# A change to a kernel

A Trainium2 kernel in raw Bass. Each change is traced through the code before it is run; then its result is given, and at the end why.

## The inputs

From the reference program:

~~~python
kernel_name = 'mk_adj_preln_d1_adj_256_38f256'
_drawn_inputs = setup_inputs
def setup_inputs(seed: int = 0):
    np.random.seed(seed)
    _w = jnp.asarray
    def _rec_inputs():
        import jax
        import jax.numpy as jnp
        _gk = jax.random.key(seed)
        x = -0.0005207 + 1.001 * jax.random.normal(jax.random.fold_in(_gk, 1), (8192, 256), jnp.float32)
        _w = (1.0 + jnp.arange(8192, dtype=jnp.float32)) ** -0.5
        _w = _w / _w.mean()
        _pij = jnp.clip(0.000488281 * _w[:, None] * _w[None, :], 0.0, 1.0)
        _a = jax.random.uniform(jax.random.fold_in(_gk, 2), (8192, 8192)) < _pij
        _a = jnp.logical_or(_a, jnp.eye(8192, dtype=bool))
        _af = _a.astype(jnp.float32)
        adj = _af
        return x, adj
    x, adj = _rec_inputs()
    def _L0_gnn_setup():
        import jax, jax.numpy as jnp
        import numpy as np
        N = 8192
        F = 256
        NEG_INF = -9000000000000000.0
        ALPHA = 0.2
        THRESH = 1e-06
        key = jax.random.key(seed)
        k1, k2, k3, k4 = jax.random.split(key, 4)
        x = jax.random.normal(k1, (N, F), jnp.float32)
        h0 = jax.random.normal(k2, (N, F), jnp.float32)
        limit = float(np.sqrt(6.0 / (2 * F + 1)) * 1.414)
        a = jax.random.uniform(k3, (2 * F, 1), jnp.float32, -limit, limit)
        temp = jnp.zeros((5,), jnp.float32)
        adj = jax.random.bernoulli(k4, 0.005, (N, N)).astype(jnp.float32)
        adj = jnp.maximum(adj, jnp.eye(N, dtype=jnp.float32))
        return {'x': x, 'h0': h0, 'a': a, 'temp': temp, 'adj': adj, 'l': 1}
    _L0_gnn_all = _L0_gnn_setup()
    _L0_gnn_in = {k: v for k, v in _L0_gnn_all.items() if k in ('h0', 'a', 'temp', )}
    del _L0_gnn_all
    return {
        "x": x,
        "adj": adj,
        "L0_gnn_h0": _L0_gnn_in["h0"],
        "L0_gnn_a": _L0_gnn_in["a"],
        "L0_gnn_temp": _L0_gnn_in["temp"],
    }
def setup_inputs(seed=0):
    import zlib
    import numpy as np
    out = dict(_drawn_inputs(seed))
    spreads = {'L0_gnn_temp': (0.0, 0.8)}
    factors = {}
    for name, (base, spread) in spreads.items():
        noise = np.random.default_rng([zlib.crc32(name.encode()), seed]).standard_normal(out[name].shape)
        drawn = base * np.exp(spread * noise) if base else spread * noise
        out[name] = jnp.asarray(drawn.astype(out[name].dtype))
    for name, factor in factors.items():
        out[name] = (out[name] * factor).astype(out[name].dtype)
    return out
~~~

## The kernel

This version passes the check below. Parts that the changes do not touch are left out, as marked.

~~~python
import concourse.bass as bass
from concourse import mybir
from contextlib import ExitStack
fp32 = mybir.dt.float32
i32 = mybir.dt.int32
bf16 = mybir.dt.bfloat16
ALU = mybir.AluOpType
ACT = mybir.ActivationFunctionType
AX = mybir.AxisListType
def adj_preln_kernel(nc, x, adj, h0, a, temp, out):
    N, F = x.shape
    P = 128
    NT = N // P
    AUG = F + 8
    COL_F2, COL_F1 = F, F + 1
    GT = 8
    HALF = N // 2
    NG = NT // GT
# ... lines 19 to 22 left out
    KR = 16
# ... lines 24 to 26 left out
    RING = 4
    FW = 512
    NB = N // FW
# ... lines 30 to 33 left out
    NEG = 9.0e15
    ALPHA = 0.2
    THRESH = 1e-6
    EPS = 1e-5
    ctx = ExitStack()
    with ctx:
        def sb(name, shape, dt=fp32):
            return ctx.enter_context(nc.sbuf_tensor(name, shape, dt))
        def pb(name, shape, dt=fp32):
            return ctx.enter_context(nc.psum_tensor(name, shape, dt))
        def sem(name):
            return ctx.enter_context(nc.semaphore(name))
        haug_d = nc.dram_tensor("haug_d", (N, AUG), fp32).ap()
        feat_d = nc.dram_tensor("feat_d", (N, F), fp32).ap()
        f2_d = nc.dram_tensor("f2_d", (NT, P), fp32).ap()
        pt_d = nc.dram_tensor("pt_d", (NT, P, N), fp32).ap()
        ident = sb("ident", [P, P])
        zeros = sb("zeros", [P, P])
        a_row = sb("a_row", [P, 2 * F])
        temp_b = sb("temp_b", [P, 5])
        coe = sb("coe", [P, 5])
        one_m = sb("one_m", [P, 5])
        one_c0 = sb("one_c0", [P, 2])
        F1 = sb("F1", [P, NT])
        F2 = sb("F2", [P, NT])
        INVZ = sb("INVZ", [P, NT])
        ROWS = sb("ROWS", [P, NT])
# ... lines 61 to 65 left out
        SW = sb("SW", [P, NT])
        SELF = sb("SELF", [P, NT])
        SELF2 = sb("SELF2", [P, NT])
        SSELF = sb("SSELF", [P, NT])
        DROP = sb("DROP", [P, NT])
        SDG = sb("SDG", [P, 2, P], bf16)
        PLACE = sb("PLACE", [P, 2 * FW - P], bf16)
        OFFS = sb("OFFS", [1, NT], i32)
        ZQ = sb("ZQ", [P, NT, 2])
        CTL = sb("CTL", [1, NT, 2], i32)
        ARR = sb("ARR", [1, NT], i32)
        kcc = sb("kcc", [1, 2])
        FLG = sb("FLG", [1, NT])
        LIST = sb("LIST", [1, NT], i32)
        COUNT = sb("COUNT", [1, 1], i32)
        R = sb("R", [P, 6 * CW + 2 * CB * AUG + AUG])
        W2 = sb("W2", [P, 2, N])
        X = R[:, 0:2 * GT * F].rearrange("p (u b f) -> p u b f", u=2, b=GT)
        HO = 2 * GT * F
        H = R[:, HO:HO + 2 * GT * AUG].rearrange("p (u b f) -> p u b f", u=2, b=GT)
        SC = R[:, 0:2 * CW].rearrange("p (u c) -> p u c", u=2)
        PC = R[:, 2 * CW:4 * CW].rearrange("p (u c) -> p u c", u=2)
        PT = R[:, 4 * CW:6 * CW].rearrange("p (u c) -> p u c", u=2)
        HB = R[:, 6 * CW:6 * CW + 2 * CB * AUG].rearrange("p (u b f) -> p u b f", u=2, b=CB)
        FB = R[:, 6 * CW:6 * CW + 2 * CB * F].rearrange("p (u b f) -> p u b f", u=2, b=CB)
# ... lines 91 to 102 left out
        SG = sb("SG", [P, 2, N], bf16)
        FOLD = sb("FOLD", [P, NB, P], bf16)
# ... lines 105 to 110 left out
        ABOVE = sb("ABOVE", [P, 1])
        DEG = sb("DEG", [P, 2, 2])
# ... lines 113 to 125 left out
        DG = sb("DG", [P, 2, KR, P])
# ... lines 127 to 149 left out
        XHO = sb("XHO", [P, 3, 2, F])
        XTS, H0S, OTS = (XHO[:, i] for i in range(3))
        KB = XHO[:, 0:2].rearrange("p a b f -> p a (b f)")
        COLS = XHO[:, 2].rearrange("p a f -> p (a f)")[:, 0:FW // 2].bitcast(bf16)
# ... lines 154 to 161 left out
        back = sb("back", [1, NT])
        ONE_R = sb("ONE_R", [1, NT])
# ... lines 164 to 171 stand in the diff
        Qc = sb("Qc", [P, 2 * CP])
        T0 = sb("T0", [P, F])
        XT, H0T, OT, FT, T2 = XTS[:, 0], H0S[:, 0], OTS[:, 0], FTS[:, 0], FTS[:, 1]
        TP = [pb(f"TP{u}", [P, CW]) for u in range(2)]
        ACCS = [pb(f"ACC{u}", [P, 2 * F])[:, 0:F] for u in range(2)]
        ACC = ACCS[0]
        MISC = pb("MISC", [P, 4 * P])
        MOV = pb("MOV", [P, 4 * P])
        SUMS, SPR = TP[0][:, FW:FW + 2 * KC], TP[1][:, FW:FW + K + 2]
        SPW = MISC[:, 0:K]
        KP = [TP[u][:, 0:FW] for u in range(2)]
        class Steps:
            def __init__(self, eng, s, base, per):
                self.eng, self.s, self.base, self.per, self.k = eng, s, base, per, 0
            def mark(self, ins):
                self.k += 1
                ins.then_inc(self.s, 1)
            def need(self):
                self.eng.wait_ge(self.s, self.base + self.k)
            def __call__(self, ins):
                self.mark(ins)
                self.need()
            def end(self):
                assert self.k == self.per, self.k
        consts_loaded = sem("consts_loaded")
        ident_made = sem("ident_made")
        exp_made = sem("exp_made")
        x_loaded = [sem(f"x_loaded{u}") for u in range(2)]
        x_free = [sem(f"x_free{u}") for u in range(2)]
        var_ready = sem("var_ready")
        sqrt_made = sem("sqrt_made")
        norm_ready = sem("norm_ready")
        h_made = sem("h_made")
        h_done = [sem(f"h_done{u}") for u in range(2)]
        h_stored = [sem(f"h_stored{u}") for u in range(2)]
        h_free = [sem(f"h_free{u}") for u in range(2)]
# ... lines 208 to 220 stand in the diff
            @block.sync
            def _(sp):
# ... lines 223 to 238 stand in the diff
                nc.gpsimd.memset(H[:, :, :, F + 2:AUG], 0.0).then_inc(pads_set, 1)
                nc.gpsimd.memset(R[:, HO + 2 * GT * AUG:], 0.0)
                nc.gpsimd.memset(ONES_K[:], 1.0)
                nc.gpsimd.memset(ABOVE[:], -2.0 ** -27)
                nc.gpsimd.iota(KB[:, 0], pattern=[[1, FW]], base=-FW // 2, channel_multiplier=0, allow_small_or_imprecise_dtypes=True)
# ... lines 244 to 256 left out
                nc.gpsimd.iota(OFFS[:].rearrange("one (g s) -> one g s", s=FW // P), pattern=[[0, NT * P // FW], [-P, FW // P]], base=FW - P, channel_multiplier=0).then_inc(tri_set, 1)
                pool.wait_ge(tri_set, 1)
# ... lines 259 to 262 left out
                nc.gpsimd.memset(ident[:], 0.0).then_inc(ident_made, 1)
                pool.wait_ge(ident_made, 1)
                nc.gpsimd.affine_select(out=ident[:], in_=ident[:], compare_op=ALU.not_equal, fill=1.0, base=0,
                                        pattern=[[-1, P]], channel_multiplier=1).then_inc(ident_made, 1)
                for u in range(2):
                    pool.sem_inc(h_free[u], 1)
                with pool.Fori(0, NG // 2) as q:
                    for u in range(2):
                        pool.wait_ge(h_done[u], q + 1)
                        pool.dma_start(haug_g[bass.ds(2 * q + u, 1)].rearrange("g p b f -> (g p) b f"), H[:, u]).then_inc(h_stored[u], 16)
                    for u in range(2):
                        pool.wait_ge(h_stored[u], 16 * q + 16)
                        pool.sem_inc(h_free[u], 1)
            @block.scalar
            def _(act):
                act.wait_ge(consts_loaded, 32)
# ... lines 279 to 361 stand in the diff
            step(nc.vector.tensor_scalar(t, hrow, coef, None, ALU.mult))
# ... lines 363 to 374 stand in the diff
        ctl_ready = sem("ctl_ready")
        edges_ready = sem("edges_ready")
# ... lines 377 to 395 left out
        def turns(eng, body, head, stop, last, between=None):
# ... lines 397 to 400 left out
            with eng.Fori(head // 2, stop // 2) as q:
                for u in range(2):
                    body(2 * q + u, q, u, lambda l: True)
            for t in range(stop, last):
# ... lines 405 to 413 stand in the diff
            return eng.value_load(CTL[0:1, bass.ds(t, 1), 1:2].rearrange("a b c -> a (b c)"), min_val=16, max_val=16 * KS1 * NT)
        def gather_slots(pool, t, g, ids, table, w, arrived):
            slots = slots_of(pool, t)
            def one(k):
                with pool.If(slots > k + 1):
# ... lines 419 to 434 stand in the diff
                                    in_offset=bass.IndirectOffsetOnAxis(ap=idt, axis=0),
                                    bounds_check=N - 1, oob_is_err=False).then_inc(arrived, 16)
        def each_slot(eng, t, do):
            slots = slots_of(eng, t)
# ... lines 439 to 454 stand in the diff
            act.drain().then_inc(done, 1)
        def products(pe, t, u, g, rw, done):
# ... lines 457 to 464 stand in the diff
                def body(t, q, u, live):
                    if live(2):
                        ts, qs, us = earlier(t, q, u, 2)
                        at_least(sp, feat_made, ts - 1)
                        sp.dma_start(HTS[:, us], haug_d[bass.ds(ts * P, P), :]).then_inc(own_h_loaded[us], 16)
                    if live(4):
                        ts, qs, us = earlier(t, q, u, 4)
                        sp.wait_ge(feat_made, ts + 1)
                        sp.dma_start(feat_d[bass.ds(ts * P, P), :], FTS[:, us]).then_inc(feat_kept[us], 16)
                    if live(-4):
# ... lines 475 to 495 stand in the diff
                                         accum_out=msm[:, u, 2:3]).then_inc(w_made, 1)
                    act.wait_ge(w_made, t + 1)
                    nc.scalar.activation(WQ[:], WS[:, u], ACT.Square, accum_out=msm[:, u, 3:4])
                    nc.scalar.copy(SW[:, bass.ds(t, 1)], WS[:, u, K:K + 1]).then_inc(sums_ready, 1)
                    diagonals(act, t, u, WS[:, u], diag_ready)
                    nc.scalar.copy(WGT[:, bass.ds(t, 1)].rearrange("p a k -> p (a k)"), WS[:, u, 0:KR])
                    nc.scalar.copy(IDX[:, bass.ds(t, 1)].rearrange("p a k -> p (a k)"), IDS[:, u])
                    nc.scalar.copy(JT[:, bass.ds(t, 1)], IDT[:, u:u + 1])
                    act.wait_ge(sums_ready, t + 1)
                    nc.scalar.copy(ZQ[:, bass.ds(t, 1)].rearrange("p a k -> p (a k)"), msm[:, u, 2:4]).then_inc(lists_kept, 1)
# ... lines 506 to 519 stand in the diff
                        weights(2 * q + u, q, u)
            @block.gpsimd
            def _(pool):
# ... lines 523 to 527 left out
                    pool.sem_inc(tail_begun, 1)
                    gather_tail(pool, G[:, u], IDT[:, u:u + 1], haug_d, AUG, gathered[u])
# ... lines 530 to 547 stand in the diff
                        pe.wait_ge(parts_ready, tb + 1)
# ... lines 549 to 555 stand in the diff
                        pe.wait_ge(diag_ready, tb + 1)
                        pe.wait_ge(rw_ready, tb + 1)
                        products(pe, tb, ub, G[:, ub], RW[:, ub], prod_ready)
                    if live(0):
                        pe.wait_ge(counts_ready, t + 1)
# ... lines 561 to 574 stand in the diff
                IOTAK = IOTAE[:, 0:K]
                ts, tt, stt = nc.vector.tensor_scalar, nc.vector.tensor_tensor, nc.vector.scalar_tensor_tensor
                mx, swap = nc.vector.max, nc.vector.match_replace
                def body(t, q, u, live):
# ... lines 579 to 581 left out
                    kk = K if isinstance(t, int) and t < HEAD else KL
# ... lines 583 to 586 left out
                    col = bass.ds(t, 1)
                    cb, cc = bass.ds(tb, 1), bass.ds(tc, 1)
                    deg, want, empty, n, neq, base, n_all, D, pre, left, end = (cnt[:, i:i + 1] for i in range(11))
# ... lines 590 to 592 left out
                    if on:
                        dve.wait_ge(folded, t + 1)
                        tt(deg, DEG[:, u, 0:1], DEG[:, u, 1:2], ALU.add).then_inc(deg_taken, 1)
                    if on_b:
                        dve.wait_ge(gathered[ub], arrival_of(dve, tb))
                        ts(M24[:], IOTAK, kb, G[:, ub, KR, COL_F2:COL_F2 + 1], ALU.is_equal, ALU.mult)
                        tt(U[:], G[:, ub, 0:KR, COL_F2], MASKD[:, ub], ALU.mult).then_inc(parts_ready, 1)
                    if on:
# ... lines 601 to 604 left out
                        swap(KB[:, 0], FOUND[:, 0:8], KP[u], EMPTY).then_inc(keys_taken[u], 1)
                        dve.wait_ge(keys_taken[u], q + 1)
# ... lines 607 to 707 left out
                    if on_c:
                        C_.need()
                        tt(FTS[:, uc], T0[:], FTS[:, uc], ALU.subtract).then_inc(feat_made, 1)
                    if on:
# ... lines 712 to 724 left out
                        ts(RC[:], NEGD[:], n_all, 0.0, ALU.add, ALU.max).then_inc(counts_ready, 1)
# ... lines 726 to 741 left out
                        stt(RE[:, u], IOTAE[:], end, AGE[:], ALU.is_lt, ALU.mult).then_inc(edges_ready, 1)
# ... lines 743 to 748 left out
                        A_.mark(ts(ROWE[:, col], SPR[:, K:K + 1], 0.0, None, ALU.add))
                        A_.need()
                        A_(stt(JNKV[:], IOTAK, ke, SPR[:, 0:K], ALU.is_equal, ALU.mult, accum_out=VE[:]))
                        ts(IDT[:, u:u + 1], VE[:], OUT, None, ALU.add).then_inc(tail_ready, 1)
                        ts(RT[:, u], IOTA1[:], ROWE[:, col], None, ALU.is_equal)
                        A_.end()
                    if on_b:
                        B_.end()
                    if on_c:
# ... lines 758 to 766 stand in the diff
                for r in range(1, NT // RING):
                    step(tt(lkey[:, 1, RING * r:RING * r + RING], lkey[:, 1, RING * r:RING * r + RING],
                            lkey[:, 1, RING * (r - 1):RING * r], ALU.add))
                nc.vector.tensor_copy(ARR[:], lkey[:, 1])
                step(stt(lkey[:, 0], FLG[:], 0.0, ONE_R[:], ALU.is_gt, ALU.mult, accum_out=ksm[:, 3:4]))
                nc.vector.tensor_copy(COUNT[:], ksm[:, 3:4])
                step(tt(lkey[:, 1], lkey[:, 0], back[:], ALU.mult))
# ... lines 774 to 814 left out
        with nc.Block() as block:
# ... lines 816 to 830 left out
            def _(act):
                act.wait_ge(f2b_loaded, 16)
                act.sem_inc(a_free, 1)
                def body(n):
                    d = tile_of(act, n)
                    with act.Fori(0, CP) as c2:
                        for u in range(2):
                            act.wait_ge(sc_free[u], n * CP + c2 + 1)
                            act.wait_ge(f2b_loaded, 16)
                            nc.scalar.activation(SC[:, u], F2B[:, bass.ds((2 * c2 + u) * CW, CW)], ACT.Identity,
                                                 bias=F1[:, bass.ds(d, 1)]).then_inc(sc_ready[u], 1)
                    act.wait_ge(max_ready, n + 1)
                    with act.Fori(0, CP) as c2:
                        for u in range(2):
                            act.wait_ge(tp_done[u], n * CP + c2 + 1)
                            act.wait_ge(f2b_loaded, 16)
                            nc.scalar.activation(PC[:, u], A[:, bass.ds((2 * c2 + u) * CW, CW)], ACT.Exp,
                                                 bias=dsm[:, 1:2], accum_out=Zc[:, bass.ds(2 * c2 + u, 1)]).then_inc(pc_ready[u], 1)
                            act.wait_ge(pc_ready[u], n * CP + c2 + 1)
                            nc.scalar.activation(SC[:, u], PC[:, u], ACT.Square,
                                                 accum_out=Qc[:, bass.ds(2 * c2 + u, 1)]).then_inc(sq_done[u], 1)
# ... lines 852 to 918 left out
            def _(pe):
# ... lines 920 to 922 left out
                def body(n):
                    pe.wait_ge(acc_free, n + 1)
                    nc.tensor.matmul(ACC, zeros[:], a_row[:, 0:F], start=True, stop=False)
                    with pe.Fori(0, CP) as c2:
                        for u in range(2):
                            cc = n * CP + c2
                            pe.wait_ge(pc_ready[u], cc + 1)
                            for b in range(CB):
                                ins = nc.tensor.transpose(TP[u][:, b * P:(b + 1) * P], PC[:, u, b * P:(b + 1) * P], ident[:])
# ... lines 932 to 934 left out
                            for b in range(CB):
                                ins = nc.tensor.matmul(ACC, PT[:, u, b * P:(b + 1) * P], HB[:, u, b, 0:F], start=False, stop=False)
# ... lines 937 to 939 left out
        def out_steps(step, acc, xr, fr, h0r, invz, rows, s, t, o, products=None):
# ... lines 941 to 950 left out
        coefs_made = sem("coefs_made")
# ... lines 952 to 958 left out
        S0A, S1A = SELF, SELF2
# ... lines 960 to 969 left out
        with nc.Block() as block:
            @block.sync
            def _(sp):
                def body(t, r, v, live):
                    if live(0):
                        sp.wait_ge(out_made, t - 3 + RING)
# ... lines 976 to 978 left out
                    if live(3):
                        ts_, rs, vs = ring_earlier(t, r, v, 3)
                        sp.wait_ge(out_made, ts_ + 1 + RING)
                        sp.dma_start(out[bass.ds(ts_ * P, P), :], OR[:, vs]).then_inc(out_kept[vs], 16)
                ring_turns(sp, body, 1, 3)
                for v in range(RING):
                    sp.wait_ge(out_kept[v], 16 * (NT // RING))
            @block.scalar
            def _(act):
                def body(t, r, v, live):
                    act.wait_ge(staged, t + 1)
                    act.wait_ge(prod2_ready, t - 1 + RING)
# ... lines 991 to 1000 left out
            def _(pe):
                def body(t, r, v, live):
                    pe.wait_ge(diag2_ready, t + 1)
                    pe.wait_ge(out_made, t - 1 + RING)
                    pe.wait_ge(gathered2[v], pe.value_load(ARR[0:1, bass.ds(t, 1)], min_val=16, max_val=16 * KS1 * NT))
                    products(pe, t, v % 2, RINGS[v], RWR[:, v], prod2_ready)
                pe.sem_inc(prod2_ready, RING)
# ... lines 1008 to 1020 stand in the diff
                    nc.vector.tensor_copy(IDR[:, v], IDX[:, bass.ds(t, 1)].rearrange("p a k -> p (a k)"))
                    nc.vector.tensor_copy(IDT[:, v:v + 1], JT[:, bass.ds(t, 1)])
                    nc.vector.tensor_copy(WSR[:, v], WGT[:, bass.ds(t, 1)].rearrange("p a k -> p (a k)")).then_inc(staged, 1)
                def finish(t, r, v):
                    step = Steps(dve, s4_step, t * 2, 2)
                    dve.wait_ge(t2_loaded[v], 48 * r + 48)
                    step(nc.vector.scalar_tensor_tensor(TR[:, v % 2], FR[:, v], S0A[:, bass.ds(t, 1)], XR[:, v], ALU.mult, ALU.add))
                    step.mark(nc.vector.scalar_tensor_tensor(TR[:, v % 2], H0R[:, v], one_c0[:, 1:2], TR[:, v % 2], ALU.mult, ALU.add))
                    at_least(dve, out_kept[v], 16 * r)
                    dve.wait_ge(prod2_ready, t + 1 + RING)
                    step.need()
                    nc.vector.scalar_tensor_tensor(OR[:, v], ACCS[v % 2], S1A[:, bass.ds(t, 1)], TR[:, v % 2], ALU.mult, ALU.add).then_inc(out_made, 1)
                    step.end()
# ... lines 1034 to 1039 stand in the diff
                ring_turns(dve, body, 1, 3)
        p2_loaded = [sem(f"p2_loaded{u}") for u in range(2)]
        p2_used = [sem(f"p2_used{u}") for u in range(2)]
# ... lines 1043 to 1049 left out
        with nc.Block() as block:
# ... lines 1051 to 1065 left out
            def _(pe):
                for u in range(2):
                    pe.sem_inc(p2_used[u], 1)
                def body(n):
                    pe.wait_ge(acc2_free, n + 1)
                    nc.tensor.matmul(ACC, zeros[:], a_row[:, 0:F], start=True, stop=False)
                    with pe.Fori(0, CP) as c2:
                        for u in range(2):
                            cc = n * CP + c2
                            pe.wait_ge(p2_loaded[u], 32 * cc + 32)
                            for b in range(CB):
                                ins = nc.tensor.matmul(ACC, PT[:, u, b * P:(b + 1) * P], FB[:, u, b], start=False, stop=False)
                            ins.then_inc(p2_used[u], 1)
                    nc.tensor.matmul(ACC, zeros[:], a_row[:, 0:F], start=False, stop=True).then_inc(acc2_ready, 1)
# ... lines 1080 to 1125 left out
~~~

## The check

Each version is built for the chip and then run in the instruction-level simulator with its race detector on. The run must end, and the outputs must be finite and agree with the reference within bounds. A version can fail by a data race, a semaphore race, a deadlock, NaN or inf, wrong values, a read of memory that it has not written, or a refusal by the build. The simulator fills memory that was never written with NaN and refuses most reads of bytes that still belong to an earlier tile.

## Change 1, to the kernel above

~~~diff
--- before.py
+++ after.py
@@ -164,8 +164,8 @@
         lkey = sb("lkey", [1, 3, NT])
         st = sb("st", [P, GT, 6])
         mv = sb("mv", [P, 5, GT])
-        sm = sb("sm", [P, 6, GT])
-        jnk = SG[:].rearrange("p u w -> p (u w)")[:, 0:2 * GT * F].rearrange("p (b f) -> p b f", f=F)
+        sm = sb("sm", [P, 2, 6, GT])
+        jnk = DG[:].rearrange("p u k e -> p (u k e)").rearrange("p (b f) -> p b f", f=F)
         f2t = sb("f2t", [NT, P])
         dsm = sb("dsm", [P, 16])
         Zc = sb("Zc", [P, 2 * CP])
@@ -208,13 +208,43 @@
         pads_set = sem("pads_set")
         prep_step = sem("prep_step")
         self_step = sem("self_step")
-        f2_all = sem("f2_all")
         f2_turned = sem("f2_turned")
         f2_copied = sem("f2_copied")
         f2_stored = sem("f2_stored")
         adj_loaded = [[sem(f"adj_loaded{u}{h}") for h in range(2)] for u in range(2)]
         diag_loaded = sem("diag_loaded")
         tri_set = sem("tri_set")
+        fold_set = sem("fold_set")
+        drop_set = sem("drop_set")
+        sg_ready = [[sem(f"sg_ready{u}{h}") for h in range(2)] for u in range(2)]
+        folded = sem("folded")
+        self_ready = sem("self_ready")
+        keys_taken = [sem(f"keys_taken{u}") for u in range(2)]
+        def half(h):
+            return slice(h * HALF, (h + 1) * HALF)
+        def at_least(eng, s, v):
+            if not (isinstance(v, int) and v <= 0):
+                eng.wait_ge(s, v)
+        def load_adj(sp, t, u, h):
+            sp.dma_start(W2[:, u, half(h)], adj[t * P:(t + 1) * P, half(h)]).then_inc(adj_loaded[u][h], 16)
+        def signs(act, t, q, u, h):
+            act.wait_ge(adj_loaded[u][h], 16 * q + 16)
+            nc.scalar.activation(SG[:, u, half(h)], W2[:, u, half(h)], ACT.Sign, scale=2.0 ** 100,
+                                 bias=ABOVE[:], accum_out=DEG[:, u, h:h + 1]).then_inc(sg_ready[u][h], 1)
+            if h == 0:
+                nc.scalar.mul(SDG[:, u], ident[:], DROP[:, bass.ds(t, 1)]).then_inc(self_ready, 1)
+        def fold(pe, t, q, u, b0, b1):
+            if b0 == 0:
+                at_least(pe, keys_taken[u], q)
+                nc.tensor.matmul(KP[u], FOLD[:, 0], COLS[:], start=True, stop=False)
+            for b in range(b0, b1):
+                if b % (NB // 2) == 0:
+                    pe.wait_ge(sg_ready[u][b // (NB // 2)], q + 1)
+                nc.tensor.matmul(KP[u], FOLD[:, b], SG[:, u, b * FW:(b + 1) * FW], start=False, stop=False)
+            if b1 == NB:
+                off = pe.value_load(OFFS[0:1, bass.ds(t, 1)], min_val=0, max_val=FW - P)
+                pe.wait_ge(self_ready, t + 1)
+                nc.tensor.matmul(KP[u], SDG[:, u], PLACE[:, bass.ds(off, FW)], start=False, stop=True).then_inc(folded, 1)
         x_g = x.rearrange("(g b p) f -> g p b f", b=GT, p=P)
         haug_g = haug_d.rearrange("(g b p) f -> g p b f", b=GT, p=P)
         with nc.Block() as block:
@@ -223,16 +253,16 @@
                 sp.dma_start(SELF[:], adj.rearrange("a b -> (a b)")[0:N * N:N + 1].rearrange("(t p) -> p t", p=P), allow_slow_non_contiguous=True).then_inc(diag_loaded, 16)
                 sp.dma_start(a_row[:], a.rearrange("f one -> one f").broadcast_to([P, 2 * F])).then_inc(consts_loaded, 16)
                 sp.dma_start(temp_b[:], temp.rearrange("(one k) -> one k", one=1).broadcast_to([P, 5])).then_inc(consts_loaded, 16)
-                with sp.Fori(0, NG // 2) as q:
-                    for u in range(2):
-                        sp.wait_ge(x_free[u], q + 1)
-                        sp.dma_start(X[:, u], x_g[bass.ds(2 * q + u, 1)].rearrange("g p b f -> (g p) b f")).then_inc(x_loaded[u], 16)
+                for g in range(NG):
+                    sp.wait_ge(x_free[g % 2], g // 2 + 1)
+                    sp.dma_start(X[:, g % 2], x_g[g]).then_inc(x_loaded[g % 2], 16)
+                    if g in (3, 4, 5):
+                        load_adj(sp, (g - 3) // 2, (g - 3) // 2, (g - 3) % 2)
+                load_adj(sp, 1, 1, 1)
                 for u in range(2):
                     for h in range(2):
-                        sp.dma_start(W2[:, u, h * HALF:(h + 1) * HALF], adj[u * P:(u + 1) * P, h * HALF:(h + 1) * HALF]).then_inc(adj_loaded[u][h], 16)
-                sp.wait_ge(f2_copied, 1)
-                sp.dma_start(f2_d, f2t[:]).then_inc(f2_stored, 16)
-                sp.wait_ge(f2_stored, 16)
+                        sp.wait_ge(sg_ready[u][h], 1)
+                        load_adj(sp, 2 + u, u, h)
             @block.gpsimd
             def _(pool):
                 nc.gpsimd.memset(zeros[:], 0.0)
@@ -279,83 +309,101 @@
                 nc.scalar.activation(coe[:], temp_b[:], ACT.Exp, scale=-1.0).then_inc(exp_made, 1)
                 for u in range(2):
                     act.sem_inc(x_free[u], 1)
-                with act.Fori(0, NG // 2) as q:
-                    for u in range(2):
-                        act.wait_ge(var_ready, 2 * q + u + 1)
-                        nc.scalar.activation(sm[:, 1], sm[:, 0], ACT.Sqrt).then_inc(sqrt_made, 1)
-                        act.wait_ge(norm_ready, 2 * q + u + 1)
-                        act.wait_ge(h_free[u], q + 1)
-                        for b in range(GT):
-                            ins = nc.scalar.activation(H[:, u, b, 0:F], X[:, u, b], ACT.Relu,
-                                                       bias=sm[:, 5, b:b + 1], scale=sm[:, 4, b:b + 1])
-                        ins.then_inc(h_made, 1)
-                        act.drain().then_inc(x_free[u], 1)
-                act.wait_ge(f2_turned, 1)
-                nc.scalar.copy(f2t[:], MISC[0:NT, 0:P]).then_inc(f2_copied, 1)
+                for g in range(NG):
+                    u = g % 2
+                    act.wait_ge(var_ready, g + 1)
+                    nc.scalar.activation(sm[:, u, 1], sm[:, u, 0], ACT.Sqrt).then_inc(sqrt_made, 1)
+                    act.wait_ge(norm_ready, g + 1)
+                    act.wait_ge(h_free[u], g // 2 + 1)
+                    for b in range(GT):
+                        ins = nc.scalar.activation(H[:, u, b, 0:F], X[:, u, b], ACT.Relu,
+                                                   bias=sm[:, u, 5, b:b + 1], scale=sm[:, u, 4, b:b + 1])
+                    ins.then_inc(h_made, 1)
+                    act.drain().then_inc(x_free[u], 1)
+                    if g == 4:
+                        act.wait_ge(tri_set, 1)
+                        act.wait_ge(drop_set, 1)
+                    if g >= 4:
+                        signs(act, (g - 4) // 2, 0, (g - 4) // 2, g % 2)
             @block.tensor
             def _(pe):
                 pe.wait_ge(ident_made, 2)
-                pe.wait_ge(f2_all, 1)
-                nc.tensor.transpose(MISC[0:NT, 0:P], F2[:], ident[:]).then_inc(f2_turned, 1)
+                pe.wait_ge(tri_set, 1)
+                pe.wait_ge(fold_set, 1)
+                fold(pe, 0, 0, 0, 0, NB)
+                fold(pe, 1, 0, 1, 0, NB // 2)
             @block.vector
             def _(dve):
-                PER = 9
+                step = Steps(dve, prep_step, 0, 4 + 9 * NG)
+                def stats(g):
+                    u = g % 2
+                    dve.wait_ge(x_loaded[u], 16 * (g // 2) + 16)
+                    for b in range(GT):
+                        ins = nc.vector.bn_stats(st[:, b, :], X[:, u, b])
+                    step(ins)
+                    nc.vector.tensor_tensor(mv[:, 0], st[:, :, 1], st[:, :, 4], ALU.add)
+                    nc.vector.tensor_tensor(mv[:, 1], st[:, :, 1], st[:, :, 4], ALU.subtract)
+                    step(nc.vector.tensor_tensor(mv[:, 2], st[:, :, 2], st[:, :, 5], ALU.add))
+                    nc.vector.tensor_tensor(mv[:, 3], mv[:, 1], mv[:, 1], ALU.mult)
+                    step(nc.vector.tensor_scalar(mv[:, 4], mv[:, 2], 1.0 / F, EPS, ALU.mult, ALU.add))
+                    nc.vector.scalar_tensor_tensor(sm[:, u, 0], mv[:, 3], 0.25, mv[:, 4], ALU.mult,
+                                                   ALU.add).then_inc(var_ready, 1)
+                def norm(g):
+                    u = g % 2
+                    dve.wait_ge(sqrt_made, g + 1)
+                    step(nc.vector.reciprocal(sm[:, u, 2], sm[:, u, 1]))
+                    step(nc.vector.tensor_tensor(sm[:, u, 3], sm[:, u, 2], sm[:, u, 0], ALU.mult))
+                    step(nc.vector.tensor_tensor(sm[:, u, 2], sm[:, u, 3], sm[:, u, 1], ALU.add))
+                    step(nc.vector.reciprocal(sm[:, u, 3], sm[:, u, 2]))
+                    step(nc.vector.tensor_scalar_mul(sm[:, u, 4], sm[:, u, 3], 2.0))
+                    nc.vector.scalar_tensor_tensor(sm[:, u, 5], mv[:, 0], -0.5, sm[:, u, 4], ALU.mult,
+                                                   ALU.mult).then_inc(norm_ready, 1)
+                def dots(g, b0, b1):
+                    u = g % 2
+                    if b0 == 0:
+                        dve.wait_ge(h_made, g + 1)
+                    for b in range(b0, b1):
+                        for k, (col, w) in enumerate(((COL_F1, a_row[:, 0:F]), (COL_F2, a_row[:, F:2 * F]))):
+                            ins = nc.vector.scalar_tensor_tensor(jnk[:, 2 * b + k], H[:, u, b, 0:F], 1.0, w, ALU.mult, ALU.mult,
+                                                                 accum_out=H[:, u, b, col:col + 1])
+                    if b1 == GT:
+                        step(ins)
+                        nc.vector.tensor_copy(F1[:, g * GT:(g + 1) * GT], H[:, u, :, COL_F1])
+                        nc.vector.tensor_copy(F2[:, g * GT:(g + 1) * GT], H[:, u, :, COL_F2]).then_inc(h_done[u], 1)
+                dve.wait_ge(pads_set, 1)
+                stats(0)
+                dve.wait_ge(ident_made, 2)
+                for b in range(NB):
+                    nc.vector.tensor_scalar_mul(FOLD[:, b], ident[:], float(2 ** (b + 8)))
+                nc.vector.tensor_scalar_mul(COLS[:], KB[:, 0], 2.0 ** -8)
+                nc.vector.tensor_scalar_mul(PLACE[:, FW - P:FW], ident[:], 2.0 ** 8).then_inc(fold_set, 1)
+                norm(0)
                 dve.wait_ge(exp_made, 1)
-                step = Steps(dve, prep_step, 0, 4)
                 step(nc.vector.tensor_scalar_add(one_m[:], coe[:], 1.0))
                 step(nc.vector.reciprocal(coe[:], one_m[:]))
                 step(nc.vector.tensor_scalar(one_m[:], coe[:], -1.0, 1.0, ALU.mult, ALU.add))
                 nc.vector.tensor_tensor(one_c0[:, 0:1], one_m[:, 1:2], coe[:, 0:1], ALU.mult)
                 step(nc.vector.tensor_tensor(one_c0[:, 1:2], one_m[:, 1:2], one_m[:, 0:1], ALU.mult))
+                for g in range(NG):
+                    if g + 1 < NG:
+                        stats(g + 1)
+                    dots(g, 0, GT // 2)
+                    if g + 1 < NG:
+                        norm(g + 1)
+                    dots(g, GT // 2, GT)
+                    if g == 0:
+                        own = Steps(dve, self_step, 0, 2)
+                        dve.wait_ge(diag_loaded, 16)
+                        own(nc.vector.tensor_scalar(SELF[:], SELF[:], 0.0, None, ALU.is_gt))
+                        own(nc.vector.tensor_scalar(SELF2[:], SELF[:], 2 * NEG, -NEG, ALU.mult, ALU.add))
+                        nc.vector.tensor_tensor(DROP[:], DROP[:], SELF[:], ALU.mult).then_inc(drop_set, 1)
+                        own.end()
                 step.end()
-                dve.wait_ge(ident_made, 2)
-                for b in range(NB):
-                    nc.vector.tensor_scalar_mul(FOLD[:, b], ident[:], float(2 ** (b + 8)))
-                nc.vector.tensor_scalar_mul(COLS[:], KB[:, 0], 2.0 ** -8)
-                dve.wait_ge(pads_set, 1)
-                nc.vector.tensor_scalar_mul(PLACE[:, FW - P:FW], ident[:], 2.0 ** 8)
-                with dve.Fori(0, NG // 2) as q:
-                    for u in range(2):
-                        step = Steps(dve, prep_step, 4 + (2 * q + u) * PER, PER)
-                        dve.wait_ge(x_loaded[u], 16 * q + 16)
-                        for b in range(GT):
-                            ins = nc.vector.bn_stats(st[:, b, :], X[:, u, b])
-                        step(ins)
-                        nc.vector.tensor_tensor(mv[:, 0], st[:, :, 1], st[:, :, 4], ALU.add)
-                        nc.vector.tensor_tensor(mv[:, 1], st[:, :, 1], st[:, :, 4], ALU.subtract)
-                        step(nc.vector.tensor_tensor(mv[:, 2], st[:, :, 2], st[:, :, 5], ALU.add))
-                        nc.vector.tensor_tensor(mv[:, 3], mv[:, 1], mv[:, 1], ALU.mult)
-                        step(nc.vector.tensor_scalar(mv[:, 4], mv[:, 2], 1.0 / F, EPS, ALU.mult, ALU.add))
-                        nc.vector.scalar_tensor_tensor(sm[:, 0], mv[:, 3], 0.25, mv[:, 4], ALU.mult,
-                                                       ALU.add).then_inc(var_ready, 1)
-                        dve.wait_ge(sqrt_made, 2 * q + u + 1)
-                        step(nc.vector.reciprocal(sm[:, 2], sm[:, 1]))
-                        step(nc.vector.tensor_tensor(sm[:, 3], sm[:, 2], sm[:, 0], ALU.mult))
-                        step(nc.vector.tensor_tensor(sm[:, 2], sm[:, 3], sm[:, 1], ALU.add))
-                        step(nc.vector.reciprocal(sm[:, 3], sm[:, 2]))
-                        step(nc.vector.tensor_scalar_mul(sm[:, 4], sm[:, 3], 2.0))
-                        nc.vector.scalar_tensor_tensor(sm[:, 5], mv[:, 0], -0.5, sm[:, 4], ALU.mult,
-                                                       ALU.mult).then_inc(norm_ready, 1)
-                        dve.wait_ge(h_made, 2 * q + u + 1)
-                        for b in range(GT):
-                            for k, (col, w) in enumerate(((COL_F1, a_row[:, 0:F]), (COL_F2, a_row[:, F:2 * F]))):
-                                ins = nc.vector.scalar_tensor_tensor(jnk[:, 2 * b + k], H[:, u, b, 0:F], 1.0, w, ALU.mult, ALU.mult,
-                                                                     accum_out=H[:, u, b, col:col + 1])
-                        step(ins)
-                        g8 = (2 * q + u) * GT
-                        nc.vector.tensor_copy(F1[:, bass.ds(g8, GT)], H[:, u, :, COL_F1])
-                        nc.vector.tensor_copy(F2[:, bass.ds(g8, GT)], H[:, u, :, COL_F2]).then_inc(h_done[u], 1)
-                        step.end()
-                dve.drain().then_inc(f2_all, 1)
-                dve.wait_ge(diag_loaded, 16)
-                step = Steps(dve, self_step, 0, 6)
-                step.mark(nc.vector.tensor_scalar(SELF[:], SELF[:], 0.0, None, ALU.is_gt))
+                step = Steps(dve, self_step, 2, 3)
                 step(nc.vector.tensor_tensor(SSELF[:], F1[:], F2[:], ALU.add))
                 step(nc.vector.scalar_tensor_tensor(SSELF[:], SSELF[:], ALPHA, SSELF[:], ALU.mult, ALU.max))
-                step(nc.vector.tensor_scalar(SELF2[:], SELF[:], 2 * NEG, -NEG, ALU.mult, ALU.add))
                 step(nc.vector.tensor_tensor(SSELF[:], SSELF[:], SELF2[:], ALU.min))
-                nc.vector.tensor_tensor(DROP[:], DROP[:], SELF[:], ALU.mult)
-                step(nc.vector.tensor_scalar(SELF2[:], SELF[:], 2.0, float(-N), ALU.mult, ALU.add))
+                nc.vector.tensor_scalar(SELF2[:], SELF[:], 2.0, float(-N), ALU.mult, ALU.add)
                 step.end()
         def feat_steps(step, acc, hrow, invz, rows, coef, t, ft):
             step(nc.vector.tensor_tensor(coef, one_m[:, 2:3], rows, ALU.subtract))
@@ -363,12 +411,8 @@
             step(nc.vector.scalar_tensor_tensor(t, acc, invz, t, ALU.mult, ALU.add))
             step(nc.vector.tensor_scalar(ft, t, -THRESH, THRESH, ALU.max, ALU.min))
             return nc.vector.tensor_tensor(ft, t, ft, ALU.subtract)
-        sg_ready = [[sem(f"sg_ready{u}{h}") for h in range(2)] for u in range(2)]
-        folded = sem("folded")
         deg_taken = sem("deg_taken")
         lists_kept = sem("lists_kept")
-        self_ready = sem("self_ready")
-        keys_taken = [sem(f"keys_taken{u}") for u in range(2)]
         own_h_loaded = [sem(f"own_h_loaded{u}") for u in range(2)]
         counts_ready = sem("counts_ready")
         sums_made = sem("sums_made")
@@ -405,9 +449,6 @@
                 body(t, t // 2, t % 2, lambda l: 0 <= t - l < NT)
         def earlier(t, q, u, l):
             return t - l, q - (l + 1 - u) // 2, (u + l) % 2
-        def at_least(eng, s, v):
-            if not (isinstance(v, int) and v <= 0):
-                eng.wait_ge(s, v)
         def slots_of(eng, t):
             return eng.value_load(CTL[0:1, bass.ds(t, 1), 0:1].rearrange("a b c -> a (b c)"), min_val=1, max_val=KS1)
         def arrival_of(eng, t):
@@ -419,16 +460,12 @@
                     pool.indirect_dma_start(out=g[:, k, 0:w], out_offset=None, in_=table,
                                             in_offset=bass.IndirectOffsetOnAxis(ap=ids[:, k:k + 1], axis=0),
                                             bounds_check=N - 1, oob_is_err=False).then_inc(arrived, 16)
-                with pool.Else():
-                    pool.nop()
             def some(k):
                 for i in range(k, k + KG):
                     one(i)
                 if k + KG < KR:
                     with pool.If(slots > k + KG + 1):
                         some(k + KG)
-                    with pool.Else():
-                        pool.nop()
             some(0)
         def gather_tail(pool, g, idt, table, w, arrived):
             pool.indirect_dma_start(out=g[:, KR, 0:w], out_offset=None, in_=table,
@@ -439,16 +476,12 @@
             def one(k):
                 with eng.If(slots > k + 1):
                     do(k)
-                with eng.Else():
-                    eng.nop()
             def some(k):
                 for i in range(k, k + KG):
                     one(i)
                 if k + KG < KR:
                     with eng.If(slots > k + KG + 1):
                         some(k + KG)
-                    with eng.Else():
-                        eng.nop()
             some(0)
         def diagonals(act, t, u, weights, done):
             each_slot(act, t, lambda k: nc.scalar.mul(DG[:, u, k], ident[:], weights[:, k:k + 1]))
@@ -457,8 +490,6 @@
             nc.tensor.matmul(ACCS[u], ZB[:], COLS[:, 0:F], start=True, stop=False)
             each_slot(pe, t, lambda k: nc.tensor.matmul(ACCS[u], DG[:, u, k], g[:, k, 0:F], start=False, stop=False))
             nc.tensor.matmul(ACCS[u], rw, g[:, KR, 0:F], start=False, stop=True).then_inc(done, 1)
-        def half(h):
-            return slice(h * HALF, (h + 1) * HALF)
         with nc.Block() as block:
             @block.sync
             def _(sp):
@@ -475,21 +506,14 @@
                         for h in range(2):
                             sp.wait_ge(sg_ready[u][h], q + 2)
                             sp.dma_start(W2[:, u, half(h)], adj[bass.ds(t * P + 4 * P, P), half(h)]).then_inc(adj_loaded[u][h], 16)
-                for u in range(2):
-                    for h in range(2):
-                        sp.wait_ge(sg_ready[u][h], 1)
-                        sp.dma_start(W2[:, u, half(h)], adj[(2 + u) * P:(3 + u) * P, half(h)]).then_inc(adj_loaded[u][h], 16)
+                sp.wait_ge(f2_copied, 1)
+                sp.dma_start(f2_d, f2t[:]).then_inc(f2_stored, 16)
                 turns(sp, body, 4, NT - 4, NT + 4)
+                sp.wait_ge(f2_stored, 16)
                 for u in range(2):
                     sp.wait_ge(feat_kept[u], 16 * (NT // 2))
             @block.scalar
             def _(act):
-                def signs(t, q, u, h):
-                    act.wait_ge(adj_loaded[u][h], 16 * q + 16)
-                    nc.scalar.activation(SG[:, u, half(h)], W2[:, u, half(h)], ACT.Sign, scale=2.0 ** 100,
-                                         bias=ABOVE[:], accum_out=DEG[:, u, h:h + 1]).then_inc(sg_ready[u][h], 1)
-                    if h == 0:
-                        nc.scalar.mul(SDG[:, u], ident[:], DROP[:, bass.ds(t, 1)]).then_inc(self_ready, 1)
                 def weights(t, q, u):
                     act.wait_ge(top_ready, t + 1)
                     nc.scalar.activation(WS[:, u], SCR[:, u], ACT.Exp, bias=msm[:, u, 1:2],
@@ -506,14 +530,13 @@
                 def body(t, q, u, live):
                     if live(-2):
                         act.wait_ge(deg_taken, t + 1)
-                        signs(t + 2, q + 1, u, 0)
+                        signs(act, t + 2, q + 1, u, 0)
                     if live(2):
                         weights(*earlier(t, q, u, 2))
                     if live(-2):
-                        signs(t + 2, q + 1, u, 1)
-                for u in range(2):
-                    for h in range(2):
-                        signs(u, 0, u, h)
+                        signs(act, t + 2, q + 1, u, 1)
+                act.wait_ge(f2_turned, 1)
+                nc.scalar.copy(f2t[:], MISC[0:NT, 0:P]).then_inc(f2_copied, 1)
                 turns(act, body, 2, NT - 2, NT - 2)
                 with act.Fori(NT // 2 - 2, NT // 2) as q:
                     for u in range(2):
@@ -530,18 +553,6 @@
                 turns(pool, body, 0, NT, NT)
             @block.tensor
             def _(pe):
-                def fold(t, q, u, b0, b1):
-                    if b0 == 0:
-                        at_least(pe, keys_taken[u], q)
-                        nc.tensor.matmul(KP[u], FOLD[:, 0], COLS[:], start=True, stop=False)
-                    for b in range(b0, b1):
-                        if b % (NB // 2) == 0:
-                            pe.wait_ge(sg_ready[u][b // (NB // 2)], q + 1)
-                        nc.tensor.matmul(KP[u], FOLD[:, b], SG[:, u, b * FW:(b + 1) * FW], start=False, stop=False)
-                    if b1 == NB:
-                        off = pe.value_load(OFFS[0:1, bass.ds(t, 1)], min_val=0, max_val=FW - P)
-                        pe.wait_ge(self_ready, t + 1)
-                        nc.tensor.matmul(KP[u], SDG[:, u], PLACE[:, bass.ds(off, FW)], start=False, stop=True).then_inc(folded, 1)
                 def body(t, q, u, live):
                     tb, qb, ub = earlier(t, q, u, 2)
                     if live(2):
@@ -549,7 +560,7 @@
                         nc.tensor.matmul(MOV[:, 0:K], RT[:, ub], M24[:], start=True, stop=False)
                         nc.tensor.matmul(MOV[:, 0:KR], ident[:], U[:], start=False, stop=True).then_inc(moved, 1)
                     if live(-1):
-                        fold(t + 1, q + u, 1 - u, NB // 2, NB)
+                        fold(pe, t + 1, q + u, 1 - u, NB // 2, NB)
                     if live(2):
                         pe.wait_ge(w_made, tb + 1)
                         nc.tensor.matmul(SPW, RE[:, ub], WS[:, ub, 0:K], start=True, stop=True).then_inc(w_spread, 1)
@@ -561,14 +572,13 @@
                         nc.tensor.matmul(SUMS[:, 0:KC], ONESB[:], RC[:], start=True, stop=True)
                         nc.tensor.matmul(SUMS[:, KC:2 * KC], TRI[:], RC[:], start=True, stop=True).then_inc(sums_made, 1)
                         if live(-2):
-                            fold(t + 2, q + 1, u, 0, NB // 4)
+                            fold(pe, t + 2, q + 1, u, 0, NB // 4)
                         pe.wait_ge(edges_ready, t + 1)
                         nc.tensor.matmul(SPR, RE[:, u], ED[:], start=True, stop=True).then_inc(spread, 1)
                         if live(-2):
-                            fold(t + 2, q + 1, u, NB // 4, NB // 2)
+                            fold(pe, t + 2, q + 1, u, NB // 4, NB // 2)
                 pe.sem_inc(prod_ready, 2)
-                fold(0, 0, 0, 0, NB)
-                fold(1, 0, 1, 0, NB // 2)
+                nc.tensor.transpose(MISC[0:NT, 0:P], F2[:], ident[:]).then_inc(f2_turned, 1)
                 turns(pe, body, 2, NT - 2, NT + 2)
             @block.vector
             def _(dve):
@@ -758,9 +768,12 @@
                         C_.end()
                 turns(dve, body, HEAD, NT, NT + 3, lambda: nc.vector.memset(TOPR[:, KL:K], 0.0))
                 list_step = sem("list_step")
-                step = Steps(dve, list_step, 0, 4 + 2 * (NT // 8) + NT // RING)
+                step = Steps(dve, list_step, 0, 7 + 2 * (NT // 8) + NT // RING)
                 dve.wait_ge(lists_kept, NT)
                 nc.vector.reciprocal(INVZ[:], ZQ[:, :, 0])
+                step(ts(lkey[:, 0], FLG[:], -1.0, 1.0, ALU.mult, ALU.add))
+                step(tt(lkey[:, 0], CTL[:, :, 0], lkey[:, 0], ALU.mult))
+                step(ts(CTL[:, :, 0], lkey[:, 0], 1.0, None, ALU.max))
                 step(ts(lkey[:, 1], CTL[:, :, 0], 16.0, None, ALU.mult))
                 step(tt(ROWS[:], ZQ[:, :, 1], INVZ[:], ALU.mult))
                 nc.vector.scalar_tensor_tensor(ROWS[:], ROWS[:], 0.5, INVZ[:], ALU.mult, ALU.mult)
@@ -1008,13 +1021,14 @@
                 ring_turns(pe, body, 0, 0)
             @block.vector
             def _(dve):
-                step = Steps(dve, coefs_made, 0, 5)
-                step(nc.vector.tensor_scalar(S0A[:], ROWS[:], coe[:, 1:2], one_c0[:, 0:1], ALU.mult, ALU.add))
-                step(nc.vector.tensor_scalar(S1A[:], S0A[:], coe[:, 3:4], -1.0, ALU.mult, ALU.mult))
-                step(nc.vector.scalar_tensor_tensor(S1A[:], S1A[:], coe[:, 1:2], INVZ[:], ALU.add, ALU.mult))
-                step(nc.vector.tensor_tensor(SW[:], S1A[:], SW[:], ALU.mult))
-                step(nc.vector.tensor_tensor(S0A[:], S0A[:], SW[:], ALU.add))
-                step.end()
+                def coefs():
+                    step = Steps(dve, coefs_made, 0, 5)
+                    step(nc.vector.tensor_scalar(S0A[:], ROWS[:], coe[:, 1:2], one_c0[:, 0:1], ALU.mult, ALU.add))
+                    step(nc.vector.tensor_scalar(S1A[:], S0A[:], coe[:, 3:4], -1.0, ALU.mult, ALU.mult))
+                    step(nc.vector.scalar_tensor_tensor(S1A[:], S1A[:], coe[:, 1:2], INVZ[:], ALU.add, ALU.mult))
+                    step(nc.vector.tensor_tensor(SW[:], S1A[:], SW[:], ALU.mult))
+                    step(nc.vector.tensor_tensor(S0A[:], S0A[:], SW[:], ALU.add))
+                    step.end()
                 def stage(t, v):
                     dve.wait_ge(prod2_ready, t - 3 + RING)
                     nc.vector.tensor_scalar(RWR[:, v], IOTA1[:], ROWE[:, bass.ds(t, 1)], WE[:, bass.ds(t, 1)], ALU.is_equal, ALU.mult)
@@ -1034,6 +1048,8 @@
                 def body(t, r, v, live):
                     if live(0):
                         stage(t, v)
+                    if isinstance(t, int) and t == 1:
+                        coefs()
                     if live(3):
                         finish(*ring_earlier(t, r, v, 3))
                 dve.sem_inc(out_made, RING)
~~~

### Trace

1. Hunks in order.
- `sm` becomes `[P, 2, 6, GT]`; `jnk` moves from `SG` to `DG`.
- `f2_all` goes; `fold_set` and `drop_set` arrive; `sg_ready`, `folded`, `self_ready`, `keys_taken`, `half`, `at_least`, `load_adj`, `signs` and `fold` are defined earlier.
- SP prep: the loop over groups is unrolled with adjacency loads into `W2` mixed in; the `f2_d` store leaves this block.
- ACT prep: unrolled, and `signs` runs at g = 4..7; the `f2t` copy leaves.
- PE prep: folds of tiles 0 and 1 replace the transpose of `F2`.
- DVE prep: split into `stats`, `norm`, `dots` and pipelined by one group; `DROP` is finished after group 0; the drain on `f2_all` and the sixth self step go.
- Edge block: the Else nops are removed; the first signs and folds are removed; the `F2` transpose (bank of `MISC`), the `f2t` copy and the `f2_d` store are added.
- List section: three steps clamp `CTL[:, :, 0]`, and the total's constant goes from 4 to 7.
- Output block: `coefs()` is called at t == 1.

2. `jnk` size: `DG` has 2*16*128 = 4096 fp32 per partition; 16 rows of F = 256 are also 4096. `SG` is thereby free for `signs`. The printed users of `DG`, `diagonals` and `products`, run in later blocks. This closes.

3. Step counts. `stats` makes 3 calls, `norm` 5 and `dots` 1 (at `b1 == GT`), so 9*8 = 72, plus 4 for the coefficients. `Steps(dve, prep_step, 0, 4 + 9 * NG)` is 76, which agrees. `own` makes 2, and `Steps(dve, self_step, 2, 3)` starts at 2 with three calls, so its waits are for 3, 4 and 5. The list section adds exactly 3 calls. All agree.

4. Does `stats(g+1)` spoil `mv` or `sm` still needed? `norm(g)` ends with a read of `mv[:, 0]`. `stats(g+1)` first runs `bn_stats` and waits through `step(ins)`; DVE is a strict FIFO and that later instruction has completed, so the read is over before `mv[:, 0]` is rewritten. `norm(g+1)` writes `sm[:, (g+1)%2, 4]`, last read by ACT's Relu of group g-1. It comes after `dots(g, 0, GT // 2)` with `dve.wait_ge(h_made, g + 1)`, so that Relu is done. For g = 1: `h_made` >= 2 covers Relu 0, and `sm[:, 0]` may be rewritten for group 2. No conflict.

5. Can the prep pipeline lock? ACT's Relu 2 waits `h_free[0]` >= 2. Pool grants it after waiting `h_done[0]` and `h_done[1]` >= 1, then `h_stored[0]` >= 16. DVE at g = 1 runs `stats(2)`, half of `dots(1)`, `norm(2)`, then the rest. `norm(2)` needs `sqrt_made` 3, which ACT posts before it waits on `h_free`. `dots(1)` then completes and `h_done[1]` rises. At g = 3, `stats(4)` needs X 4, freed by the drain after Relu 2; Relu 4 needs `dots(3)`, whose own wait is for `h_made` 4 and whose second half stands behind `norm(4)`, which needs `sqrt_made` 5, again posted before ACT waits on `h_free`. At g = 7 there is no next group. No cycle.

6. Adjacency loads: SP at g = 3, 4, 5 calls `load_adj` with (0,0,0), (0,0,1), (1,1,0), then `load_adj(sp, 1, 1, 1)`. ACT's signs at g = 4..7 take (0,h0), (0,h1), (1,h0), (1,h1), each at `adj_loaded` >= 16. SP then waits `sg_ready[u][h]` >= 1 and loads tile 2+u, giving 32. In the next block `signs(act, t + 2, q + 1, ...)` at t = 0 waits for 32, and SP's load of tile 4 waits `sg_ready` >= 2. The counts fit.

7. Inputs of the early folds. `FOLD`, `COLS` and `PLACE` come from DVE before `fold_set`; PE waits on it, `tri_set` and `ident_made`. DVE waits `ident_made` 2, which Pool reaches after `pool.wait_ge(tri_set, 1)`. That orders the printed `KB` and `ABOVE` writes. `SDG` needs `DROP`, awaited through `drop_set`, and PE waits `self_ready`. The initial writes of `DROP` and of the rest of `PLACE` are in lines left out. The two KP tiles start with `start=True`, and `keys_taken` is skipped at q = 0. Nothing printed breaks.

8. Which waits went with the removed drain? The old code had `dve.drain().then_inc(f2_all, 1)` between the last copies into `F1`, `F2` and the sum that reads them. In the new code the last trip, g = 7, u = 1, ends:
`step(ins)`
`nc.vector.tensor_copy(F1[:, g * GT:(g + 1) * GT], H[:, u, :, COL_F1])`
`nc.vector.tensor_copy(F2[:, g * GT:(g + 1) * GT], H[:, u, :, COL_F2]).then_inc(h_done[u], 1)`.
`own` ran only at g == 0. `step.end()` is a Python assertion and emits nothing. Building the new `Steps` emits nothing either.

9. The next DVE instruction is therefore `step(nc.vector.tensor_tensor(SSELF[:], F1[:], F2[:], ALU.add))`. It reads all 64 columns, including 56..63 of both arrays. Does a wait cover the copies? `prep_step` was last waited at 76 by the `step(ins)` in front of them. The copies do not increment `prep_step`; the second increments `h_done[1]` to 4, on which only Pool waits. The `self_step` wait is placed after the add, since `__call__` marks first and needs second. So no wait lies between writer and reader.

10. Is queue order enough on DVE? The Trainium skill's VectorE page, in its DRAIN section, says that the automatic pipeline flush does not make a same-engine read-after-write safe; an adjacent reader saw the tail of the writer's output stale, and a semaphore or an intervening DVE op removes it. For `F2` there is no intervening op: copy and add are neighbours. The `F1` copy has one op between, but still no semaphore. The surrounding code uses `step` for each such dependency, for example before `mv[:, 3]` reads `mv[:, 1]`. Thus `F2[:, 56:64]` is read while its write may still be in flight, on every schedule. The suspicion stands.

11. `MISC` in the edge block: PE's transpose writes it before `f2_turned`, ACT copies it, and PE's next printed write, `SPW`, waits `w_made` tb+1. ACT posts that after the copy on its FIFO queue, so the bank is not shared in time. `f2t` is read by SP after `f2_copied`. `F2` is read there after the block boundary.

12. Removed Else nops: neither branch carried an increment, so no count depends on them. The clamp `lkey[:, 0]` to `CTL` to `lkey[:, 1]` waits at each step. `coefs()` at t == 1 precedes the first `finish` at t = 3, which reads `S0A` and `S1A`; whether the head of `ring_turns` passes t = 1 as an int is in lines left out.

13. Ranking: the only printed fault is the unordered VectorE write of `F2` (with `F1`) followed by the `SSELF` add, at the end of the prep block. It does not depend on timing between engines, and it comes before the edge block. The race detector is expected to report it as a data race.

Verdict before the run: it fails with a data race (chance of passing: 13 in 100).

### Result

The version failed with a data race.

~~~text
RaceCondition: Single-core race (core 0)
READ(F1) without proper synchronization with prior op WRITE(F1) which is DVE instruction #329, but this READ is only synchronized with DVE instructions through #328.
Prior Instruction I-770 : DVE TensorCopy wait:S[prep_step]>=76 out=[dt.float32@F1_set+56:[[64, 128], [1, 8]]] in=[dt.float32@R_set+6465:[[10632, 128], [264, 8]]] 
Current Instruction I-772 : DVE TensorTensor out=[dt.float32@SSELF_set:[[64, 128], [1, 64]]] in=[dt.float32@F1_set:[[64, 128], [1, 64]], dt.float32@F2_set:[[64, 128], [1, 64]]] op=AluOpType.add  update:S[self_step]++1
~~~

## Trying a fix

Steps 8 to 10 found this fault. I-770 is the last copy into `F1`, DVE #329, columns 56 to 63; I-772 is the `SSELF` add. Synchronization through #328 is the wait for `prep_step` 76. The repair must await both copies; `h_done[1]` at `NG // 2` does.

~~~diff
--- before.py
+++ after.py
@@ -400,4 +400,5 @@
                         own.end()
                 step.end()
+                dve.wait_ge(h_done[1], NG // 2)
                 step = Steps(dve, self_step, 2, 3)
                 step(nc.vector.tensor_tensor(SSELF[:], F1[:], F2[:], ALU.add))
~~~

The `F2` copies for g = 1, 3, 5 and 7 each raise `h_done[1]` once, so the count of 4 arrives only with the last one. The `F1` copy stands before it in the same in-order queue. DVE waits on its own earlier work, so no cycle arises, and no step total changes. The remaining risk is a second fault in the edge block or in left-out lines, such as a reader of the now unawaited last `SELF2` write. Chance of passing: 82 in 100.

The patched version passed the check.

The run confirms that the added wait on `h_done[1]` closes the reported race; the patched version was not run on a chip. It cures the fault and orders no more than the two copies that the add reads. It keeps the rest of the change. The forecast's doubt about `SELF2` guessed at left-out lines; the pass shows no fault there in the simulator.

## Why change 1 failed

A VectorE instruction that reads what an earlier VectorE instruction wrote needs a wait that covers the writer's completion, or a drain between the two; queue order is not enough. The rule comes from the check and from the Trainium skill's VectorE page. Before the change, `dve.drain().then_inc(f2_all, 1)` stood between the loop and the add. On a chip, the adjacent `F2` copy may be read stale, which is inferred from that page and was not run; the `F1` copy has one op between, which that page says removed the staleness.

The trace in hindsight. The verdict before the run was right. Steps 8 to 10 decided it, and they hold on the missing order.

Step 10's "on every schedule" fits that missing order; stale data on a chip was not run. The message names `F1`; `F2`, which step 10 put first, was not reported.

The counts recount: 4 + 9*8 = 76, self steps 2 + 3, and the list section's constant 4 + 3 = 7. Step 12's "neither branch carried an increment" holds only for the removed Else branches: the If branch in `gather_slots` carries `.then_inc(arrived, 16)`, which the change leaves in place. Steps 7 and 12 rested in part on left-out lines. The patched version passed with one added wait, which settles for the simulator the doubts about `DROP`, `PLACE` and `coefs()`.

To carry over. When a drain is removed or a loop's tail is joined to the code after it, check that the last writes of the final trip are covered by an increment, on them or on a later VectorE compute instruction, that the next reader on the same VectorE queue waits for, or that a drain still stands between them; a wait placed in front of those writes does not cover them.
